# A change to a kernel

A Trainium2 kernel in raw Bass for eight cores. Each change is traced through the code before it is run; then its result is given, and at the end why.

## The inputs

From the reference program:

~~~python
kernel_name = 'mk_conv_preact_d1_conv_nchw192_9b1ea6'
_drawn_inputs = setup_inputs
def setup_inputs(seed: int = 0):
    np.random.seed(seed)
    _w = jnp.asarray
    def _rec_inputs():
        import jax
        import jax.numpy as jnp
        _gk = jax.random.key(seed)
        x = -0.0002221 + 1 * jax.random.normal(jax.random.fold_in(_gk, 1), (2, 192, 256, 256), jnp.float32)
        return x
    x = _rec_inputs()
    def _L0_conv_setup():
        import jax, jax.numpy as jnp
        import numpy as np
        DIM = 192
        HEADS = 8
        EPS = 1e-12
        def _l2norm(t):
            n = jnp.sqrt(jnp.sum(t * t, axis=-1, keepdims=True))
            return t / jnp.maximum(n, EPS)
        key = jax.random.key(seed)
        k1, k2, k3, k4 = jax.random.split(key, 4)
        b, c, h, w = (2, DIM, 256, 256)
        x = jax.random.normal(k1, (b, c, h, w), dtype=jnp.float32)
        qkv_w = jax.random.normal(k2, (3 * c, c), dtype=jnp.float32) * (1.0 / np.sqrt(c))
        dw_w = jax.random.normal(k3, (3 * c, 1, 3, 3), dtype=jnp.float32) * (1.0 / 3.0)
        proj_w = jax.random.normal(k4, (c, c), dtype=jnp.float32) * (1.0 / np.sqrt(c))
        temperature = jnp.ones((HEADS, 1, 1), dtype=jnp.float32)
        return {'x': x, 'qkv_w': qkv_w, 'dw_w': dw_w, 'proj_w': proj_w, 'temperature': temperature}
    _L0_conv_all = _L0_conv_setup()
    _L0_conv_in = {k: v for k, v in _L0_conv_all.items() if k in ('qkv_w', 'dw_w', 'proj_w', 'temperature', )}
    del _L0_conv_all
    return {
        "x": x,
        "L0_conv_qkv_w": _L0_conv_in["qkv_w"],
        "L0_conv_dw_w": _L0_conv_in["dw_w"],
        "L0_conv_proj_w": _L0_conv_in["proj_w"],
        "L0_conv_temperature": _L0_conv_in["temperature"],
    }
def setup_inputs(seed=0):
    import zlib
    import numpy as np
    out = dict(_drawn_inputs(seed))
    spreads = {'L0_conv_temperature': (1.0, 0.2)}
    factors = {}
    for name, (base, spread) in spreads.items():
        noise = np.random.default_rng([zlib.crc32(name.encode()), seed]).standard_normal(out[name].shape)
        drawn = base * np.exp(spread * noise) if base else spread * noise
        out[name] = jnp.asarray(drawn.astype(out[name].dtype))
    for name, factor in factors.items():
        out[name] = (out[name] * factor).astype(out[name].dtype)
    return out
~~~

## The kernel

This version passes the check below. Parts that the changes do not touch are left out, as marked.

~~~python
from contextlib import ExitStack
import numpy as np
from concourse import mybir
ALU = mybir.AluOpType
ACT = mybir.ActivationFunctionType
F32 = mybir.dt.float32
AX_X = mybir.AxisListType.X
CORES = 8
P = 128
BATCH, C, H, W = 2, 192, 256, 256
HEADS, HC = 8, 24
CHUNKS = 8
ROWS1 = H // CHUNKS
ROW_GROUPS, CHUNK_GROUPS = 2, 2
ROWS2 = ROWS1 // ROW_GROUPS
OWN = CHUNKS // CHUNK_GROUPS
REST = C - P
SETS1, SETS2 = ROWS1 + 2, ROWS2 + 2
PAD = W + 2
LQ, LK = HC * OWN, HC * CHUNKS
GROUP = 32
MAIN_HEADS = P // GROUP
EXTRA = GROUP - HC
OUT_COLS = W + W // 2
LATE_HEADS = [6, 7, 4, 5]
# ... lines 26 to 38 left out
BANK = 512
DMA = 16
TAPS = [(dy, dx) for dy in range(3) for dx in range(3)]
LAST = len(TAPS) - 1
CHUNK_HALVES, ROW_PAIRS = "own chunks, others", "even rows, odd rows"
TILES = {"k0": (8, C, None), "q0": (4, 0, None), "k_rest": (4, C + P, CHUNK_HALVES), "q_rest": (4, P, ROW_PAIRS),
         "v0": (8, 2 * C, None), "v_rest": (4, 2 * C + P, CHUNK_HALVES)}
NAMES = list(TILES)
SLOTS = {name: n for name, (n, _, _) in TILES.items()}
STAGE1, STAGE2 = NAMES[:4], NAMES[4:]
FIRST_SLOT = {name: sum(SLOTS[m] for m in NAMES[:i]) for i, name in enumerate(NAMES)}
ALL_SLOTS = sum(SLOTS.values())
QK_SLOTS = sum(SLOTS[m] for m in STAGE1)
USED_BY = {"k0": "v0", "q0": "v_rest"}
RING_OF = {v: k for k, v in USED_BY.items()} | {m: m for m in STAGE1}
DVE_TILES = ["k0", "q0", "k_rest"]
PRODUCTS = {m: 3 if m == "k0" else 2 for m in DVE_TILES + STAGE2}
def products(m, r):
# ... lines 57 to 64 stand in the diff
    return sum(products(m, i) - 1 for i in range(r) if products(m, i)) + n
U_RING = {"k0": 4, "q0": 4, "k_rest": 4, "q_rest": 2}
def u_schedule():
    def fills(g):
        tiles = STAGE2 if g >= SETS1 else ["q_rest"] + DVE_TILES if g % 2 else DVE_TILES
# ... lines 70 to 78 left out
def small_fill_schedule():
    order = []
    for r in range(ROWS1):
        order += [(m, r, j) for m in ("k0", "q0") for j in range(SLOTS[m] // 2)]
        if r % 2 == 0:
            order += [("q_rest", r, j) for j in range(2)]
        order += [("k_rest", r, j) for j in range(2)]
        if r == 1:
            order += [("bias", 0, 0)]
# ... lines 88 to 105 stand in the diff
                     edge_mask_in, out):
    first_fills1, step_fills1, step_fills2 = u_schedule()
    u_order = first_fills1 + sum(step_fills1, []) + sum(step_fills2, [])
    u_index = {f: n for n, f in enumerate(u_order)}
    u_banks = [FIRST_BANKS[n % len(FIRST_BANKS)] if n < len(first_fills1) else n % 2 for n in range(len(u_order))]
    small_index = {f: n for n, f in enumerate(small_fill_schedule())}
    late_index = {f: n for n, f in enumerate(late_schedule())}
    def u_count(g, tile):
        return u_index[g, tile, SLOTS[tile] // 2 - 1] + 1
# ... lines 115 to 120 left out
    with ExitStack() as ctx:
        nc.disable_value_cache = True
        ctx.enter_context(nc.allow_non_contiguous_dma("norms of a few KB are permuted"))
        def sb(name, shape, dt=F32):
            return ctx.enter_context(nc.sbuf_tensor(name, shape, dt))
        def sem(name):
            return ctx.enter_context(nc.semaphore(name))
        w_main, w_rest = sb("w_main", [P, 3 * C]), sb("w_rest", [P, 3 * C])
        taps = sb("taps", [P, len(TILES), 9])
# ... lines 130 to 151 left out
        result = sb("result", [P, 2, OWN, OUT_COLS])
# ... lines 153 to 166 left out
        def conv_of(m, r):
            if m in STAGE1:
                return conv[m][r % 3]
            return conv[m][(r - 1) % 4] if r else conv[RING_OF[m]][(ROWS1 + r) % 3]
# ... lines 171 to 176 left out
        at = u_mem[:, u_start["q_rest"]:u_start["q_rest"] + 2 * CHUNKS * P].rearrange("p (s n) -> p s n", n=P)
        at_main = at[:, 0:CHUNKS]
        at_half = {"rest": at[:, CHUNKS:CHUNKS + OWN], "extra": at[:, CHUNKS + OWN:]}
        attended = [qk_mem[:, n * HEADS * W:(n + 1) * HEADS * W].rearrange("p (b w) -> p b w", b=4) for n in range(2)]
        proj = u_mem[:, u_start["k_rest"]:u_start["k_rest"] + HEADS * C].rearrange("p (h o) -> p h o", h=HEADS)
        v_extra = [u_mem[:, a:a + OWN * W].rearrange("p (s w) -> p s w", w=W)
                   for a in (u_start["k_rest"] + HEADS * C, u_start["k_rest"] + HEADS * C + OWN * W)]
        psum = ctx.enter_context(nc.psum_tensor("psum", [P, 8, BANK], F32))
# ... lines 185 to 192 stand in the diff
        gn_read, gn_step, gn_dve = sem("gn_read"), sem("gn_step"), sem("gn_dve")
        gn_pe, gn_act, bn_folded = sem("gn_pe"), sem("gn_act"), sem("bn_folded")
        weights_scaled, bias_ready, pads_zeroed, diag_made = sem("weights_scaled"), sem("bias_ready"), sem("pads_zeroed"), sem("diag_made")
        x_loaded = [sem("x_loaded0"), sem("x_loaded1")]
        u_ready, u_evac = sem("u_ready"), sem("u_evac")
        product_made = {m: sem(f"product_made_{m}") for m in PRODUCTS}
        product_added = {m: sem(f"product_added_{m}") for m in PRODUCTS}
        taps_done = {m: sem(f"taps_done_{m}") for m in NAMES}
        small_ready, small_evac = sem("small_ready"), sem("small_evac")
        pair_half, pair_ready, pair_evac = sem("pair_half"), sem("pair_ready"), sem("pair_evac")
        squared = sem("squared")
        scores_done = sem("scores_done")
        sums_ready, roots_ready, norms_ready, norm_step = sem("sums_ready"), sem("roots_ready"), sem("norms_ready"), sem("norm_step")
        norms_stored, scales_loaded = sem("norms_stored"), sem("scales_loaded")
# ... lines 207 to 215 stand in the diff
        squares = [(m, r, part) for r in range(ROWS1) for m in STAGE1 if m != "q_rest" or r % 2 == 0 for part in range(SLOTS[m] // 4)]
        squared_at = {square: n + 1 for n, square in enumerate(squares)}
        def used(engine, m, r):
            engine.wait_ge(small_ready, small_index[m, r, SLOTS[m] // 2 - 1 if m != "q_rest" else 1] + 1)
# ... lines 220 to 222 left out
        def _(sp):
            x_gn = x_img.rearrange("c h w -> (c h) w").rearrange("(p r) w -> p r w", p=P)
            def gn_load(k):
                r, n = GN_PARTS[k]
                sp.dma_start(gn_in[k % GN_RING][:, 0:n * W], x_gn[:, r:r + n, :]).then_inc(gn_loaded[k % GN_RING], DMA)
            def load_set(g):
                if g >= 2:
                    sp.wait_ge(u_ready, set_count(g - 2))
# ... lines 231 to 237 left out
            for tile, source in ((group_avg[:, :], group_avg_in), (group_sel[:, :, :], group_sel_in),
                                 (w_main[:, :], w_qkv_t[0:P, :]), (w_rest[0:REST, :], w_qkv_t[P:C, :]),
                                 (w_rest[REST:P, :], w_qkv_t[P:C, :]), (edge_mask[:, :, :], edge_mask_in)):
                sp.dma_start(tile, source).then_inc(consts_loaded, DMA)
            load_set(0)
            for tile, source in ((taps[:, :, :], taps_in), (ident[:, :], ident_in),
                                 (temp[:, :], temperature.partition_broadcast(LQ))):
                sp.dma_start(tile, source).then_inc(late_consts_loaded, DMA)
            load_set(1)
            def copy_input(r):
                sp.dma_start(out[:, r], x_own[:, r]).then_inc(input_copied, DMA)
            for g in range(2, SETS1 + 4):
                load_set(g)
                if g % 2 and 5 <= g < 5 + 2 * ROWS2:
                    copy_input((g - 5) // 2)
            def load_proj():
                sp.wait_ge(taps_done["k_rest"], tap_count("k_rest", ROWS1 - 1, LAST))
# ... lines 255 to 264 stand in the diff
                sp.wait_ge(taps_done["v0"], tap_count("v0", r, LAST))
# ... lines 266 to 278 stand in the diff
                at = FIRST_SLOT
                sp.dma_start(k_norms[0:P, :], inv[:, at["k0"]:at["k0"] + CHUNKS]).then_inc(norms_stored, DMA)
                for half in range(2):
                    sp.dma_start(k_norms[P:C, OWN * half:OWN * (half + 1)],
                                 inv[REST * half:REST * (half + 1), at["k_rest"]:at["k_rest"] + CHUNKS // 2]).then_inc(norms_stored, DMA)
                sp.dma_start(q_norms[0:P, :], inv[:, at["q0"]:at["q0"] + OWN]).then_inc(norms_stored, DMA)
                for n in range(2):
                    sp.dma_start(q_norms[P:C, 2 * n:2 * n + 2],
                                 inv[REST * n:REST * (n + 1), at["q_rest"]:at["q_rest"] + 2]).then_inc(norms_stored, DMA)
                sp.wait_ge(norms_stored, 6 * DMA)
                sp.dma_start(row_scale[:, :], q_norms.rearrange("(h c) s -> (c s) h", h=HEADS)).then_inc(scales_loaded, DMA)
                sp.wait_ge(pair_ready, ROWS1 // 2)
                sp.dma_start(u_mem[0:LQ, u_start["q_rest"]:u_start["q_rest"] + HEADS * LK],
                             k_norms.rearrange("(o c) s -> o (c s)", o=1).partition_broadcast(LQ)).then_inc(scales_loaded, DMA)
            load_proj()
# ... lines 294 to 307 stand in the diff
                pool.wait_ge(product_made[m], made(m, r, n))
                pool.dma_start(conv_of(m, r), product_of[m], accum_op=ALU.add).then_inc(product_added[m], DMA)
            def add_products(tiles, r):
                for n in range(1, max(PRODUCTS[m] for m in tiles)):
                    for m in tiles:
# ... lines 313 to 322 stand in the diff
            for r in range(ROWS1):
                if r + 2 < ROWS1:
                    add_product("k0", r + 2, 2)
                if r % 2 and 1 < r and r + 2 < ROWS1:
                    add_product("q0", r + 2, 1)
                    add_product("k_rest", r + 2, 1)
                if r + 3 < ROWS1:
                    add_product("k0", r + 3, 1)
                if (r % 2 or r == 0) and r + 3 < ROWS1:
# ... lines 332 to 338 stand in the diff
                    pool.wait_ge(logits_ready, 1)
                    pool.memset(at, 0.0).then_inc(at_zeroed, 1)
# ... lines 341 to 346 stand in the diff
            pe.wait_ge(gn_dve, 1)
            pe.matmul(psum[:, 0, 0:2], group_avg[:, :], gn[:, 0:2], start=True, stop=True).then_inc(gn_pe, 1)
            pe.wait_ge(gn_dve, 2)
            pe.matmul(psum[:, 1, 0:2], group_sel[:, 0, :], gn[:, 4:6], start=True, stop=True)
            pe.matmul(psum[:, 1, 2:4], group_sel[:, 1, :], gn[:, 4:6], start=True, stop=True).then_inc(gn_pe, 1)
            for n in range(WARM_UP):
                pe.matmul(psum[:, 7, 0:W], group_avg[:, :], conv_mem[:, 35, :], start=n == 0, stop=n + 1 == WARM_UP)
            pe.wait_ge(gn_dve, 4)
            pe.wait_ge(weights_scaled, 2)
            def biases(tiles, bank, at=0):
                for i, m in enumerate(tiles, at):
                    n, col, halves = TILES[m]
                    rows, parts = (REST, 2) if halves else (P, 1)
                    for half in range(parts):
                        bias = bank[rows * half:rows * (half + 1), i:i + 1]
                        pe.matmul(bias, w_main[:, col:col + rows], gn_shift[:, 0:1], start=True, stop=False)
                        mm = pe.matmul(bias, w_rest[0:REST, col:col + rows], gn_shift[0:REST, 1:2], start=False, stop=True)
# ... lines 364 to 366 left out
            def first_conv(fills):
                for pair in (fills[n:n + 2] for n in range(0, len(fills), 2)):
                    last = []
                    for g, m, j in pair:
                        f = u_index[g, m, j]
                        if g not in seen:
                            seen.add(g)
                            pe.wait_ge(x_loaded[g % 2], DMA * (g // 2 + 1))
                        before = [n for n in range(f) if u_banks[n] == u_banks[f]]
                        if before:
                            pe.wait_ge(u_evac, before[-1] + 1)
                        n, col, halves = TILES[m]
                        bank = psum[:, u_banks[f], :]
                        s = 4 * (j // 2) + j % 2
                        parts = [(bank, P, s, g)]
                        if halves == CHUNK_HALVES:
                            parts = [(bank[REST * half:REST * (half + 1)], REST, OWN * half + s, g) for half in range(2)]
                        elif halves == ROW_PAIRS:
                            parts = [(bank[REST * half:REST * (half + 1)], REST, s, g - 1 + half) for half in range(2)]
                        for to, width, s, x_set in parts:
                            pe.matmul(to, w_main[:, col:col + width], x_ring[:, x_set % 2, s:s + 3:2, :], start=True, stop=False)
                        last.append((parts, col))
                    for parts, col in last:
                        for to, width, s, x_set in parts:
                            rows, slot = slice(REST * (s % 2), REST * (s % 2 + 1)), CHUNKS + s // 2
                            mm = pe.matmul(to, w_rest[rows, col:col + width], x_ring[rows, x_set % 2, slot:slot + 2, :],
                                           start=False, stop=True)
                        mm.then_inc(u_ready, 1)
# ... lines 395 to 428 left out
            def to_pixels(m, r, fills):
                for j in fills:
# ... lines 431 to 434 left out
                    for a in range(4):
# ... lines 436 to 442 left out
                        mm = pe.transpose(to, conv_of(m, r)[:, s, P * half:P * (half + 1)], ident[:, :])
                    mm.then_inc(small_ready, 1)
            def make_scores(r, heads_of=range(HEADS)):
                if 0 in heads_of:
                    pe.wait_ge(small_evac, max(small_index["k_rest", r, 1], small_index["q_rest", r - r % 2, 1]) + 1)
                for h in heads_of:
                    heads = slice(HC * h, HC * (h + 1))
                    for half in range(2):
                        mm = pe.matmul(psum[0:LQ, 4 + h // 2, LK * (h % 2):LK * (h % 2 + 1)],
# ... lines 452 to 477 left out
            biases(STAGE1[1:], psum[:, 3, :], 1).then_inc(gn_pe, 1)
            first_conv(first_fills1[4:])
            pe.wait_ge(bias_ready, 4)
            for r in range(ROWS1):
                if r:
                    by_pixels(r - 1, step_fills1[r])
                else:
                    first_conv(step_fills1[0])
                if r == 0:
                    for part in range(2):
                        convolve_row_pair(r, part)
                if r == 2:
# ... lines 490 to 496 stand in the diff
                pe.wait_ge(at_zeroed, 2)
                by_slot = logits_mem[0:LQ, :].rearrange("p (n s) -> p s n", s=CHUNKS)
                for j in range(4):
                    bank = late_bank(("attn", 0, j))
                    for i in range(OWN):
                        for g in range(4):
# ... lines 503 to 506 left out
                            mm = pe.matmul(bank[GROUP * g:GROUP * (g + 1), LQ * i:LQ * (i + 1)], by_slot[:, s, HC * h:HC * h + GROUP],
                                           ident[0:LQ, 0:LQ], start=True, stop=True)
                            if i == OWN - 1:
                                mm.then_inc(attn_transposed, 1)
            def attend_main(n):
                v0 = conv_of("v0", n)
                pe.wait_ge(taps_done["v0"], tap_count("v0", n, LAST))
                if n == 0:
                    pe.wait_ge(late_evac, 4)
                for s in range(CHUNKS):
                    for j in range(4):
                        f, rows = ("attended", n, j), slice(GROUP * j, GROUP * j + HC)
                        if s == 0:
                            free_late(f)
                        pe.matmul(late_bank(f)[:, 0:W], at_main[rows, s, :], v0[rows, s, :], start=s == 0, stop=s == CHUNKS - 1)
            def attend_half(n, phase):
                data = {"rest": conv_of("v_rest", n), "extra": v_extra[n % 2]}
                if phase == 0:
                    pe.wait_ge(taps_done["v_rest"], tap_count("v_rest", n, LAST))
                    pe.wait_ge(extra_copied[n % 2], EXTRA_COPIES * DMA * (n // 2 + 1))
                else:
                    pe.wait_ge(half_attended, 4 * (n + 1))
                for s in range(OWN):
                    for j in range(4):
                        part = "rest" if (j < 2) == (phase == 0) else "extra"
                        to = j if phase == 0 else (j + 2) % 4
                        rows = slice(GROUP * j, GROUP * j + HC)
                        mm = pe.matmul(late_bank(("attended", n, to))[:, W:2 * W], at_half[part][rows, s, :], data[part][rows, s, :],
                                       start=phase == 0 and s == 0, stop=phase == 1 and s == OWN - 1)
                        if s == OWN - 1:
                            mm.then_inc(attended_made if phase else half_attended, 1)
            def project(n):
                if n == 0:
                    pe.wait_ge(proj_loaded, DMA)
                order = [(h, j, half) for j in range(4) for half, h in enumerate((j, LATE_HEADS[j]))]
                for i, (h, j, half) in enumerate(order):
                    if half == 0:
                        pe.wait_ge(late_evac, late_index["attended", n, j] + 1)
                    for s in range(OWN):
                        f, rows = ("projected", n, s), slice(GROUP * s, GROUP * s + HC)
                        if i == 0:
                            free_late(f)
                        mm = pe.matmul(late_bank(f)[:, 0:W], proj[rows, h, 0:P], attended[n % 2][rows, j, W * half:W * (half + 1)],
                                       start=i == 0, stop=i == HEADS - 1)
                        if i == HEADS - 1:
                            mm.then_inc(projected, 1)
                for i, (h, j, half) in enumerate(order):
                    for s in range(OWN):
                        f, rows = ("projected", n, s), slice(GROUP * s, GROUP * s + HC)
                        for e in range(2):
                            px = W * half + P * e
                            mm = pe.matmul(late_bank(f)[REST * e:REST * (e + 1), W:OUT_COLS], proj[rows, h, P:C],
# ... lines 559 to 636 stand in the diff
                for g, m, j in fills:
                    if g == SETS1 and j == 0:
                        act.wait_ge(bias_ready, 5)
                    if g == 0 and m == STAGE1[1] and j == 0:
                        act.wait_ge(bias_ready, 4)
                    f, t = u_index[g, m, j], g - first_set(m)
                    place = g % 4 if m != "q_rest" else g // 2 % 2
                    if j == 0 and g >= 4:
                        before = g - 4
                        if m == "q_rest":
                            act.wait_ge(pair_ready, (before - 1) // 2 + 1)
                        else:
                            tile, row, rows = (RING_OF[m], before, ROWS1) if before < SETS1 else (m, before - SETS1, ROWS2)
                            if row >= rows:
                                act.wait_ge(taps_done[tile], tap_count(tile, rows - 1, 5 if row == rows else LAST))
                            else:
                                if products(tile, row):
                                    act.wait_ge(product_made[tile], made(tile, row, products(tile, row) - 1))
                                row, k = (row - 1, 5) if products(tile, row) == 3 else (row, 2)
                                act.wait_ge(taps_done[tile], tap_count(tile, row, k))
                    act.wait_ge(u_ready, f + 1)
                    s0 = 4 * (j // 2) + j % 2
                    rows = u[m][:, place, s0:s0 + 3:2, 1:W + 1]
                    bank = psum[:, u_banks[f], :].rearrange("p (s w) -> p s w", s=2)
                    first = 1 if m == "q_rest" else 0
                    if t in (first, (SETS1 if m in STAGE1 else SETS2) - 1):
                        edge = 0 if t == first else 1
                        for s in range(2):
                            slot = FIRST_SLOT[m] + s0 + 2 * s
                            ins = act.activation(rows[:, s], bank[:, s], ACT.Identity, bias=edge_bias[:, edge, slot:slot + 1])
                    else:
                        i = NAMES.index(m)
                        ins = act.activation(rows, bank, ACT.Identity, bias=u_bias[:, i:i + 1])
                    ins.then_inc(u_evac, 1)
            def take_pixels(m, r, fills):
                for j in fills:
# ... lines 673 to 675 left out
                    if m == "k0":
                        to = k_t[:, j // 2, 0:P, 4 * (j % 2):4 * (j % 2 + 1)]
                    elif m == "k_rest":
                        to = k_t[:, j, P:C, :].rearrange("p c (e s) -> p c e s", e=2)
                    elif m == "q0":
                        to = q_t[:, r % 2, j, 0:P, :]
                    else:
                        to = q_t[:, :, j, P:C, :]
# ... lines 684 to 830 left out
            def take_attended(n):
                act.wait_ge(attended_made, 4 * (n + 1))
                if n >= 2:
                    act.wait_ge(projected, 12 * (n - 1))
                for j in range(4):
                    act.activation(attended[n % 2][:, j, :], late_bank(("attended", n, j)), ACT.Identity).then_inc(late_evac, 1)
            def take_out(n):
                if n >= 2:
                    act.wait_ge(out_stored[n % 2], DMA * (n // 2))
                act.wait_ge(projected, 12 * (n + 1))
                for s in range(OWN):
                    act.activation(result[:, n % 2, s, :], late_bank(("projected", n, s))[:, 0:OUT_COLS], ACT.Identity).then_inc(late_evac, 1)
            def exps():
                act.wait_ge(max_ready, 1)
                for h in range(HEADS):
                    ins = act.activation(logits[:, h, :], logits[:, h, :], ACT.Exp, bias=soft[:, 1, h:h + 1],
                                         accum_out=soft[:, 2, h:h + 1])
                ins.then_inc(exps_ready, 1)
# ... lines 849 to 865 stand in the diff
                if not attended_in(r):
                    take_u(sum(parts[1:], []))
                if r == 1:
# ... lines 869 to 886 stand in the diff
                dve.wait_ge(gn_read, parts)
                dve.bn_aggr(gn[:, 0:2], bn_stats[:, 0:6 * chunks]).then_inc(bn_folded, 1)
                dve.wait_ge(bn_folded, 1)
                dve.memset(bn_stats[:, FOLDED:FOLDED + 1], float(BN * chunks)).then_inc(bn_folded, 1)
                dve.tensor_copy(bn_stats[:, FOLDED + 1:FOLDED + 2], gn[:, 0:1]).then_inc(bn_folded, 1)
                dve.tensor_scalar(bn_stats[:, FOLDED + 2:FOLDED + 3], gn[:, 1:2], float(BN * chunks), None, ALU.mult).then_inc(bn_folded, 1)
            at = 0
            for k, (_, n) in enumerate(GN_PARTS):
                dve.wait_ge(gn_loaded[k % GN_RING], DMA * (k // GN_RING + 1))
# ... lines 896 to 931 left out
            def biases(part, bank):
                dve.wait_ge(gn_pe, 3 + part.start)
                dve.tensor_copy(u_bias[:, part], psum[:, bank, part]).then_inc(bias_ready, 1)
# ... lines 935 to 939 left out
            biases(slice(0, 1), 2)
            dve.wait_ge(late_consts_loaded, LATE_CONSTS * DMA)
            i = NAMES.index("q_rest")
            for half in range(2):
                rows = slice(REST * half, REST * (half + 1))
                ins = dve.tensor_tensor(diag[rows, :, :],
                                        ident[rows, rows].rearrange("p (o m) -> p o m", o=1).to_broadcast([REST, len(TAPS), REST]),
# ... lines 947 to 965 stand in the diff
                if k == products(m, r):
                    if k:
                        dve.wait_ge(product_added[m], DMA * added(m, r, k - 1))
                else:
                    dve.wait_ge(taps_done[m], tap_count(m, r, k - 1))
                if dx == 0 and (dy == 2 or r == 0) or (k == products(m, r) and r == 0):
                    dve.wait_ge(u_evac, u_count(g + dy, m))
                i = NAMES.index(m)
                if k == 0:
                    if m in STAGE2:
                        used(dve, RING_OF[m], ROWS1 - 3)
                    dve.tensor_scalar(acc, u[m][:, (g + dy) % 4, :, dx:dx + W], taps[:, i, k:k + 1], None, ALU.mult).then_inc(
# ... lines 978 to 981 left out
            def first_row(tiles, done=0):
                order = [(m, 3 * dy + dx) for dy in range(3) for m in tiles for dx in range(3)]
# ... lines 984 to 1010 left out
            def make_logits():
                dve.wait_ge(scores_done, ROWS1)
                dve.wait_ge(scales_loaded, 2 * DMA)
                small(dve.tensor_tensor(row_scale[:, :], row_scale[:, :], temp[:, :], ALU.mult), soft_step, 1)
                for h in range(HEADS):
                    ins = dve.scalar_tensor_tensor(logits[:, h, :], psum[0:LQ, 4 + h // 2, LK * (h % 2):LK * (h % 2 + 1)],
                                                   row_scale[:, h:h + 1], k_scale[:, h, :], ALU.mult, ALU.mult)
                small(ins, logits_ready, 1)
                small(dve.tensor_reduce(soft[:, 0], logits[:, :, :], AX_X, ALU.max), soft_step, 2)
                dve.tensor_scalar(soft[:, 1], soft[:, 0], -1.0, None, ALU.mult).then_inc(max_ready, 1)
            def divide():
                dve.wait_ge(exps_ready, 1)
                small(dve.reciprocal(soft[:, 3], soft[:, 2]), soft_step, 3)
                dve.tensor_tensor(logits[:, :, :], logits[:, :, :],
# ... lines 1025 to 1044 stand in the diff
def v_channels():
    main = [list(range(HC * h, HC * (h + 1))) for h in range(HEADS)]
    extra = main[4] + main[5]
    parts = [main[h] + extra[EXTRA * n:EXTRA * (n + 1)] for n, h in enumerate((0, 1, 2, 3, 6, 7))]
    return np.array(sum(parts, []))
def edge_masks(order, row_group):
    mask = np.ones((P, 2, ALL_SLOTS), np.float32)
    for m in NAMES:
        first, last = (True, True) if m in STAGE1 else (row_group == 0, row_group == ROW_GROUPS - 1)
        for half in range(2):
# ... lines 1055 to 1089 left out
        rows = np.stack(chunks, axis=2)
        rest = np.concatenate([rows[P:, :, 0::2], rows[P:, :, 1::2]])
# ... lines 1092 to 1115 left out
    for (b, own, r0), result in zip(places, results):
# ... lines 1117 to 1122 left out
~~~

## The check

Each version is built for the chip and then run in the instruction-level simulator with its race detector on. The run must end, and the outputs must be finite and agree with the reference within bounds. A version can fail by a data race, a semaphore race, a deadlock, NaN or inf, wrong values, a read of memory that it has not written, or a refusal by the build. The simulator fills memory that was never written with NaN and refuses most reads of bytes that still belong to an earlier tile.

## Change 1, to the kernel above

~~~diff
--- before.py
+++ after.py
@@ -57,8 +57,6 @@
     return 0 if r == 0 else min(2, PRODUCTS[m]) if r == 1 else PRODUCTS[m]
 def tap_count(m, r, k):
     return sum(len(TAPS) - products(m, n) for n in range(r)) + k - products(m, r) + 1
-def half_taps(m, half, k):
-    return tap_count(m, ROWS2 - 1, k) + half * (len(TAPS) - products(m, ROWS2 - 1))
 def made(m, r, n):
     return sum(products(m, i) for i in range(r)) + n + 1
 def added(m, r, n):
@@ -88,18 +86,21 @@
     return order
 def late_schedule():
     order = [("attn", 0, j) for j in range(4)]
-    for n in range(ROWS2):
+    for n in range(LAST_ROW - 2):
         order += [(what, n, j) for what in ("attended", "projected") for j in range(4)]
+    assert len(order) == END_FIRST
+    for what, n in END_ORDER:
+        order += [(what, n, j) for j in range(4)]
     return order
 FIRST_BANKS = [0, 1, 6, 7]
 WARM_UP = 7
-CAUGHT_UP = ROWS2 - 1
 LAST_ROW = ROWS2 - 1
-LATE_BANKS = 6
+LATE_BANKS, END_BANKS = 6, 8
+END_ORDER = [("attended", LAST_ROW - 2), ("attended", LAST_ROW - 1), ("projected", LAST_ROW - 2), ("projected", LAST_ROW - 1),
+             ("attended", LAST_ROW), ("projected", LAST_ROW)]
+END_FIRST = 4 + 8 * (LAST_ROW - 2)
 def attended_in(r):
-    if r < 2:
-        return []
-    return [r - 2] if r < CAUGHT_UP else [r - 2, r - 1] if r == CAUGHT_UP else [r - 1]
+    return [r - 2] if 2 <= r < LAST_ROW else []
 def parted(r, fills):
     return [fills] if r == 2 else [fills[n:n + 2] for n in range(0, len(fills), 2)]
 def conv_preact_core(nc, x_img, x_k, x_v, x_own, w_qkv_t, taps_in, proj_in, temperature, ident_in, group_avg_in, group_sel_in,
@@ -185,8 +186,8 @@
         def small_bank(f):
             return psum[:, 2 + small_index[f] % 2, :]
         def late_bank(f):
-            if f[:2] == ("projected", LAST_ROW) and f[2] >= 2:
-                return psum[:, f[2] - 2, :]
+            if late_index[f] >= END_FIRST:
+                return psum[:, (late_index[f] - END_FIRST) % END_BANKS, :]
             return psum[:, 2 + late_index[f] % LATE_BANKS, :]
         consts_loaded, late_consts_loaded = sem("consts_loaded"), sem("late_consts_loaded")
         gn_loaded = [sem(f"gn_loaded{q}") for q in range(GN_RING)]
@@ -207,9 +208,10 @@
         logits_ready, max_ready, exps_ready, soft_step, attn_ready = (sem("logits_ready"), sem("max_ready"), sem("exps_ready"),
                                                                      sem("soft_step"), sem("attn_ready"))
         proj_loaded, at_zeroed, attn_transposed = sem("proj_loaded"), sem("at_zeroed"), sem("attn_transposed")
-        extra_copied, last_copied = [sem("extra_copied0"), sem("extra_copied1")], sem("last_copied")
+        extra_copied = [sem("extra_copied0"), sem("extra_copied1")]
         half_attended, attended_made, projected, late_evac = (sem("half_attended"), sem("attended_made"), sem("projected"),
                                                               sem("late_evac"))
+        last_main_evac = sem("last_main_evac")
         input_copied = sem("input_copied")
         out_stored = [sem("out_stored0"), sem("out_stored1")]
         CONSTS, LATE_CONSTS, EXTRA_COPIES = 6, 3, 12
@@ -255,10 +257,10 @@
                 sp.dma_start(proj, proj_in).then_inc(proj_loaded, DMA)
             v0_extra = [((GROUP * j + HC, OWN * half), REST * half + (EXTRA * j if j < 3 else GROUP)) for half in range(2) for j in range(4)]
             v_rest_extra = [((REST * half + GROUP * j + HC, 0), REST * half + GROUP + EXTRA * (j + 1)) for half in range(2) for j in range(2)]
-            def copy_extra(r, tile, sources, copied, px=slice(0, W)):
+            def copy_extra(r, tile, sources, copied):
                 for rows, to in sources:
-                    sp.dma_start(v_extra[r % 2][to:to + EXTRA, :, px],
-                                 conv_of(tile, r)[rows[0]:rows[0] + EXTRA, rows[1]:rows[1] + OWN, px]).then_inc(copied, DMA)
+                    sp.dma_start(v_extra[r % 2][to:to + EXTRA, :, :],
+                                 conv_of(tile, r)[rows[0]:rows[0] + EXTRA, rows[1]:rows[1] + OWN, :]).then_inc(copied, DMA)
             def gather_extra(r):
                 if r >= 2:
                     sp.wait_ge(attended_made, 4 * (r - 1))
@@ -266,13 +268,6 @@
                 copy_extra(r, "v0", v0_extra, extra_copied[r % 2])
                 sp.wait_ge(taps_done["v_rest"], tap_count("v_rest", r, LAST))
                 copy_extra(r, "v_rest", v_rest_extra, extra_copied[r % 2])
-            def gather_last():
-                sp.wait_ge(attended_made, 4 * (LAST_ROW - 1))
-                for e, copied in enumerate((extra_copied[LAST_ROW % 2], last_copied)):
-                    sp.wait_ge(taps_done["v0"], half_taps("v0", e, LAST))
-                    copy_extra(LAST_ROW, "v0", v0_extra, copied, slice(P * e, P * (e + 1)))
-                    sp.wait_ge(taps_done["v_rest"], half_taps("v_rest", e, LAST))
-                    copy_extra(LAST_ROW, "v_rest", v_rest_extra, copied, slice(P * e, P * (e + 1)))
             def store_norms():
                 sp.wait_ge(norms_ready, 1)
                 inv = nrm[:, 3]
@@ -294,14 +289,12 @@
             for r in range(ROWS2 + 1):
                 if r + 4 < SETS2:
                     load_set(SETS1 + r + 4)
-                if r - 1 == LAST_ROW:
-                    gather_last()
-                elif r:
+                if r:
                     gather_extra(r - 1)
                 if r == 1:
                     store_norms()
-            for q in range(2):
-                sp.wait_ge(out_stored[q], DMA * ROWS2 // 2)
+            sp.wait_ge(out_stored[0], DMA * ROWS2 // 2)
+            sp.wait_ge(out_stored[1], DMA * (ROWS2 // 2 + 1))
         @block.gpsimd
         def _(pool):
             def add_product(m, r, n):
@@ -313,10 +306,13 @@
                         if n < products(m, r):
                             add_product(m, r, n)
             def add_out(r):
-                pool.wait_ge(late_evac, late_index["projected", r, 3] + (5 if r == LAST_ROW else 1))
+                pool.wait_ge(late_evac, late_index["projected", r, 3] + 1)
                 if r == 0:
                     pool.wait_ge(input_copied, DMA * ROWS2)
                 pool.dma_start(out[:, r], result[:, r % 2], accum_op=ALU.add).then_inc(out_stored[r % 2], DMA)
+            def add_last(cols):
+                pool.dma_start(out[:, LAST_ROW, :, cols], result[:, LAST_ROW % 2, :, cols], accum_op=ALU.add).then_inc(
+                    out_stored[LAST_ROW % 2], DMA)
             for r in range(1, 3):
                 for m in DVE_TILES:
                     add_product(m, r, 1)
@@ -332,7 +328,7 @@
                     add_product("q0", r + 3, 1)
                     add_product("k_rest", r + 3, 1)
             add_products(STAGE2, 1)
-            for r in range(ROWS2 + 1):
+            for r in range(LAST_ROW):
                 if r + 2 < ROWS2:
                     add_products(STAGE2, r + 2)
                 if r == 1:
@@ -341,6 +337,12 @@
                     pool.memset(logits_mem[0:LQ, HEADS * LK:], 0.0).then_inc(at_zeroed, 1)
                 for n in attended_in(r):
                     add_out(n)
+            for n in (LAST_ROW - 2, LAST_ROW - 1):
+                add_out(n)
+            pool.wait_ge(last_main_evac, OWN)
+            add_last(slice(0, W))
+            pool.wait_ge(late_evac, len(late_index))
+            add_last(slice(W, OUT_COLS))
         @block.tensor
         def _(pe):
             pe.wait_ge(consts_loaded, CONSTS * DMA)
@@ -490,7 +492,12 @@
                     free_small(("bias", 0, 0))
                     biases(STAGE2, small_bank(("bias", 0, 0))).then_inc(small_ready, 1)
             def free_late(f):
-                if late_index[f] >= LATE_BANKS:
+                if late_index[f] >= END_FIRST + END_BANKS // 2:
+                    pe.wait_ge(late_evac, late_index[f] - END_BANKS + 1)
+                elif late_index[f] >= END_FIRST:
+                    pe.wait_ge(u_evac, len(u_order))
+                    pe.wait_ge(late_evac, END_FIRST - 4)
+                elif late_index[f] >= LATE_BANKS:
                     pe.wait_ge(late_evac, late_index[f] - LATE_BANKS + 1)
             def transpose_attn():
                 pe.wait_ge(attn_ready, 1)
@@ -559,78 +566,28 @@
                                            attended[n % 2][rows, j, px:px + P], start=i == 0, stop=i == HEADS - 1)
                             if i == HEADS - 1:
                                 mm.then_inc(projected, 1)
-            def attend_last(e):
-                r, px, late = LAST_ROW, slice(P * e, P * (e + 1)), slice(W + P * e, W + P * (e + 1))
-                v0, v_rest, extra = conv_of("v0", r), conv_of("v_rest", r), v_extra[r % 2]
-                pe.wait_ge(taps_done["v0"], half_taps("v0", e, LAST))
-                for s in range(CHUNKS):
-                    for j in range(4):
-                        f, rows = ("attended", r, j), slice(GROUP * j, GROUP * j + HC)
-                        if s == 0 and e == 0:
-                            free_late(f)
-                        pe.matmul(late_bank(f)[:, px], at_main[rows, s, :], v0[rows, s, px], start=s == 0, stop=s == CHUNKS - 1)
-                pe.wait_ge(taps_done["v_rest"], half_taps("v_rest", e, LAST))
-                if e == 0:
-                    pe.wait_ge(extra_copied[r % 2], EXTRA_COPIES * DMA * (r // 2 + 1))
-                else:
-                    pe.wait_ge(last_copied, EXTRA_COPIES * DMA)
-                for phase in range(2):
-                    if phase:
-                        pe.wait_ge(half_attended, 4 * (r + 1 + e))
-                    for s in range(OWN):
-                        for j in range(4):
-                            rest = (j < 2) == (phase == 0)
-                            to = j if phase == 0 else (j + 2) % 4
-                            rows = slice(GROUP * j, GROUP * j + HC)
-                            mm = pe.matmul(late_bank(("attended", r, to))[:, late], at_half["rest" if rest else "extra"][rows, s, :],
-                                           (v_rest if rest else extra)[rows, s, px], start=phase == 0 and s == 0, stop=phase == 1 and s == OWN - 1)
-                            if s == OWN - 1:
-                                mm.then_inc(attended_made if phase else half_attended, 1)
-            def project_last(e):
-                r = LAST_ROW
-                order = [(h, j, half) for j in range(4) for half, h in enumerate((j, LATE_HEADS[j]))]
-                if e == 0:
-                    pe.wait_ge(u_evac, len(u_order))
-                for i, (h, j, half) in enumerate(order):
-                    if half == 0:
-                        pe.wait_ge(late_evac, late_index["attended", r, j] + 1 + 4 * e)
-                    px = slice(W * half + P * e, W * half + P * (e + 1))
-                    for s in range(OWN):
-                        f, rows = ("projected", r, s), slice(GROUP * s, GROUP * s + HC)
-                        if i == 0 and e == 0 and s < 2:
-                            free_late(f)
-                        mm = pe.matmul(late_bank(f)[:, P * e:P * (e + 1)], proj[rows, h, 0:P], attended[r % 2][rows, j, px],
-                                       start=i == 0, stop=i == HEADS - 1)
-                        if i == HEADS - 1:
-                            mm.then_inc(projected, 1)
-                for i, (h, j, half) in enumerate(order):
-                    px = slice(W * half + P * e, W * half + P * (e + 1))
-                    for s in range(OWN):
-                        f, rows = ("projected", r, s), slice(GROUP * s, GROUP * s + HC)
-                        mm = pe.matmul(late_bank(f)[REST * e:REST * (e + 1), W:OUT_COLS], proj[rows, h, P:C], attended[r % 2][rows, j, px],
-                                       start=i == 0, stop=i == HEADS - 1)
-                        if i == HEADS - 1:
-                            mm.then_inc(projected, 1)
             by_pixels(ROWS1 - 1, step_fills2[0])
-            for r in range(1, ROWS2):
+            for r in range(1, LAST_ROW):
                 parts = parted(r, step_fills2[r])
                 first_conv(sum(parts[0:1], []))
                 if r == 2:
                     transpose_attn()
-                for i, n in enumerate(attended_in(r)):
+                for n in attended_in(r):
                     attend_main(n)
                     attend_half(n, 0)
-                    if i == 0:
-                        first_conv(sum(parts[1:2], []))
+                    first_conv(sum(parts[1:2], []))
                     attend_half(n, 1)
-                    if i == 0:
-                        first_conv(sum(parts[2:], []))
+                    first_conv(sum(parts[2:], []))
                     project(n)
                 if not attended_in(r):
                     first_conv(sum(parts[1:], []))
-            for e in range(2):
-                attend_last(e)
-                project_last(e)
+            for what, n in END_ORDER:
+                if what == "attended":
+                    attend_main(n)
+                    for phase in range(2):
+                        attend_half(n, phase)
+                else:
+                    project(n)
         @block.scalar
         def _(act):
             def take_u(fills):
@@ -849,17 +806,15 @@
             take_step(ROWS1 - 1, step_fills2[0])
             act.wait_ge(sums_ready, 1)
             act.activation(nrm[:, 0], sumsq[:, :], ACT.Sqrt).then_inc(roots_ready, 1)
-            for r in range(1, ROWS2):
+            for r in range(1, LAST_ROW):
                 parts = parted(r, step_fills2[r])
                 take_u(sum(parts[0:1], []))
                 if r == 2:
                     take_attn()
-                for i, n in enumerate(attended_in(r)):
-                    if i == 0:
-                        take_u(sum(parts[1:2], []))
+                for n in attended_in(r):
+                    take_u(sum(parts[1:2], []))
                     take_attended(n)
-                    if i == 0:
-                        take_u(sum(parts[2:], []))
+                    take_u(sum(parts[2:], []))
                     if r == 2:
                         begin_products(STAGE2, r + 2)
                     take_out(n)
@@ -869,18 +824,20 @@
                     exps()
                 if r != 2 and r + 2 < ROWS2:
                     begin_products(STAGE2, r + 2)
-            r = LAST_ROW
-            act.wait_ge(projected, 12 * (r - 1))
-            for e in range(2):
-                act.wait_ge(attended_made, 4 * (r + 1 + e))
-                for j in range(4):
-                    act.activation(attended[r % 2][:, j, :].rearrange("p (b e w) -> p b e w", b=2, e=2)[:, :, e],
-                                   late_bank(("attended", r, j)).rearrange("p (b e w) -> p b e w", b=2, e=2)[:, :, e],
-                                   ACT.Identity).then_inc(late_evac, 1)
-            act.wait_ge(out_stored[r % 2], DMA * (r // 2))
-            act.wait_ge(projected, 12 * r + 16)
+            for what, n in END_ORDER[:-1]:
+                if what == "attended":
+                    take_attended(n)
+                else:
+                    take_out(n)
+            act.wait_ge(out_stored[LAST_ROW % 2], DMA * (LAST_ROW // 2))
+            act.wait_ge(projected, 12 * LAST_ROW + OWN)
             for s in range(2):
-                act.activation(result[:, r % 2, s, :], late_bank(("projected", r, s))[:, 0:OUT_COLS], ACT.Identity).then_inc(late_evac, 1)
+                act.activation(result[:, LAST_ROW % 2, s, 0:W], late_bank(("projected", LAST_ROW, s))[:, 0:W], ACT.Identity).then_inc(
+                    last_main_evac, 1)
+            act.wait_ge(projected, 12 * ROWS2)
+            for s in range(2):
+                act.activation(result[:, LAST_ROW % 2, s, W:OUT_COLS], late_bank(("projected", LAST_ROW, s))[:, W:OUT_COLS],
+                               ACT.Identity).then_inc(late_evac, 1)
         @block.vector
         def _(dve):
             def fold(parts, chunks):
@@ -947,19 +904,6 @@
                                         taps[rows, i, :].rearrange("p (k o) -> p k o", o=1).to_broadcast([REST, len(TAPS), REST]),
                                         ALU.mult)
             ins.then_inc(diag_made, 1)
-            def half_tap(m, half, k):
-                g, (dy, dx), first = SETS1 + LAST_ROW, TAPS[k], products(m, LAST_ROW)
-                px = slice(P * half, P * (half + 1))
-                acc = conv_of(m, LAST_ROW)[:, :, px]
-                if k > first:
-                    dve.wait_ge(taps_done[m], half_taps(m, half, k - 1))
-                elif half == 0:
-                    dve.wait_ge(product_added[m], DMA * added(m, LAST_ROW, k - 1))
-                if dx == 0 and dy == 2:
-                    dve.wait_ge(u_evac, u_count(g + dy, m))
-                i = NAMES.index(m)
-                dve.scalar_tensor_tensor(acc, u[m][:, (g + dy) % 4, :, dx + P * half:dx + P * (half + 1)], taps[:, i, k:k + 1], acc, ALU.mult,
-                                         ALU.add).then_inc(taps_done[m], 1)
             def tap(m, r, k):
                 g, (dy, dx) = first_set(m) + r, TAPS[k]
                 acc = conv_of(m, r)
@@ -1025,20 +969,20 @@
                                   soft[:, 3].rearrange("p (h o) -> p h o", o=1).to_broadcast([LQ, HEADS, LK]), ALU.mult).then_inc(attn_ready, 1)
             later = {(1, 3): sum_squares, (1, 4): norms, (2, 2): make_logits, (2, 6): divide}
             first_row(STAGE2)
-            for r in range(1, LAST_ROW):
+            for r in range(1, ROWS2):
                 order = [(m, k) for k in range(len(TAPS)) for m in STAGE2 if k >= products(m, r)]
                 for m, k in order:
                     tap(m, r, k)
                     if m == STAGE2[-1] and (r, k) in later:
                         later[r, k]()
-            for half in range(2):
-                for k in range(products("v0", LAST_ROW), len(TAPS)):
-                    for m in STAGE2:
-                        half_tap(m, half, k)
             dve.wait_ge(out_stored[LAST_ROW % 2], DMA * (LAST_ROW // 2))
-            dve.wait_ge(projected, 12 * LAST_ROW + 16)
+            dve.wait_ge(projected, 12 * LAST_ROW + OWN)
             for s in range(2, OWN):
-                dve.tensor_copy(result[:, LAST_ROW % 2, s, :], late_bank(("projected", LAST_ROW, s))[:, 0:OUT_COLS]).then_inc(late_evac, 1)
+                dve.tensor_copy(result[:, LAST_ROW % 2, s, 0:W], late_bank(("projected", LAST_ROW, s))[:, 0:W]).then_inc(last_main_evac, 1)
+            dve.wait_ge(projected, 12 * ROWS2)
+            for s in range(2, OWN):
+                dve.tensor_copy(result[:, LAST_ROW % 2, s, W:OUT_COLS], late_bank(("projected", LAST_ROW, s))[:, W:OUT_COLS]).then_inc(
+                    late_evac, 1)
 def chunk_order(group):
     own = list(range(OWN * group, OWN * (group + 1)))
     return own + [s for s in range(CHUNKS) if s not in own]
~~~

### Trace

1. Hunks in order.
- `half_taps` is removed, so `taps_done` counts are per row only.
- `late_schedule` now lists rows 0..12, then `END_ORDER`. `END_BANKS = 8`, `END_FIRST` is new, and `attended_in(r)` covers r = 2..14.
- `late_bank` uses all eight PSUM banks from `END_FIRST` on.
- `last_copied` goes and `last_main_evac` comes.
- SP: `gather_last` goes and row 15 uses `gather_extra`. The last `out_stored[1]` wait grows by one DMA.
- Pool: `add_last` stores row 15 in two column parts.
- PE: `free_late` gets two new branches, `attend_last` and `project_last` go, and `END_ORDER` drives the tail.
- ACT: the tail follows `END_ORDER`, and row 15 is read out in two parts.
- DVE: row 15 uses plain `tap`, and slots 2 and 3 are read out in two parts.

2. Indices. ROWS2 = 16 and LAST_ROW = 15, so `END_FIRST` = 4 + 8·13 = 108. The list before the assert holds 4 + 13·8 = 108, so the assert holds. The tail is attended 13 = 108..111, attended 14 = 112..115, projected 13 = 116..119, projected 14 = 120..123, attended 15 = 124..127, projected 15 = 128..131. Total 132. Their banks are 0-3, 4-7, 0-3, 4-7, 0-3, 4-7.

3. Is each bank free at its first write in the tail? Row 12 has attended 100..103 and projected 104..107. With `2 + late_index[f] % LATE_BANKS`, 102 and 103 sit in banks 2 and 3, and 104..107 in banks 4..7.
- Attended 13 waits `late_evac` >= 104, which covers 102 and 103. It also waits `u_evac` >= `len(u_order)`, which covers banks 0 and 1.
- Attended 14 waits 105..108, which is projected 12 read out of banks 4..7.
- Projected 13 waits 109..112; projected 14 waits 113..116; attended 15 waits 117..120; projected 15 waits 121..124. Each is the bank's previous tenant.
All increments up to 128 come from ACT in index order. Bank reuse closes.

4. Can `pe.wait_ge(u_evac, len(u_order))` hang, since the PE and ACT loops now stop at r = 14 and skip `step_fills2[15]`? The body of `u_schedule` is left out. Slices such as `sum(parts[0:1], [])` tolerate an empty step, and both engines drop the same step. The printed lines show no missing fill, so no finding rests on this.

5. Tail order and deadlock. PE runs attend 13, attend 14, project 13, project 14, attend 15, project 15. ACT runs take_attended 13 and 14, take_out 13 and 14, take_attended 15.
- `take_attended(14)` waits `projected` >= 12·13, rows 0..12, already issued by PE. `take_attended(15)` waits 168, rows 0..13, so `attended[1]` is no longer being read by project 13.
- `gather_extra(15)` waits `attended_made` >= 56, rows 0..13. It makes 8 + 4 = 12 copies, which matches `EXTRA_COPIES`.
- `attend_half` phase 1 waits `half_attended` 4·(n+1). Each row's phase 0 adds 4, so 64 arrives for row 15.
No cycle appears.

6. Counts at the end. `last_main_evac` gets 2 from ACT and 2 from DVE, equal to `OWN` = 4. `late_evac` reaches 128 after attended 15, then 2 + 2, equal to 132. DVE's increments need `projected` >= 192, past every PE wait on `late_evac`. `out_stored[1]` gets rows 1..13 (7 DMAs) plus two `add_last`, 9·16 = 144 = `DMA * (ROWS2 // 2 + 1)`. The reuse wait of 112 can be met only by rows 1..13, since the row 15 stores come after it. Pool's row loop still reaches `add_products(STAGE2, 15)` at r = 13 and adds rows 0..12; rows 13 and 14 follow. The two `add_last` DMAs touch columns 0:256 and 256:384, so they do not overlap.

7. DVE row 15 now calls `tap` like every earlier row, so `tap_count("v0", 15, LAST)` is what attend 15 and `gather_extra(15)` wait for. `begin_products` last acts at r = 13 for row 15, as r + 2 < 16 requires. This closes.

8. The early main read. `project(15)` first accumulates columns 0:W of the four banks, with `projected` += 1 per slot at i == HEADS - 1: four increments, taking the count from 180 to 184. It then runs 8·4·2 = 64 matmuls into `late_bank(f)[REST * e:REST * (e + 1), W:OUT_COLS]`, adding eight more, to 192.
ACT waits `act.wait_ge(projected, 12 * LAST_ROW + OWN)`, which is 184, and reads `late_bank(("projected", LAST_ROW, s))[:, 0:W]` for s = 0, 1, banks 4 and 5. DVE waits the same 184 and reads banks 6 and 7.
Does anything keep PE out of those banks during the reads? The second loop of `project` has no wait, and PE never waits on `last_main_evac`; only Pool does. At 184 PE goes straight on to write columns 256..383 of banks 4..7.

9. Are disjoint columns enough? The bank is 512 fp32 wide, so 0:256 and 256:384 lie in the same bank. The reads cover all 128 partitions, and the writes with e = 0 and 1 cover partitions 0..63 and 64..127, so every quadrant is shared. The Trainium skill's PSUM page states that a TensorE write and a ScalarE or VectorE access to one bank and quadrant at once collide, disjoint columns included, and that guarding must be by bank and quadrant, not by address. So the conflict stands.

10. Does the removed code have this overlap? It waited `12 * r + 16`, all of the row's matmuls, before any read of the projected banks. For its half-row attended reads, `project_last(0)` waited on the `late_evac` of all four banks before `attend_last(1)` wrote them again. Likewise `take_out` waits for all 12 increments. The early read is therefore new. ACT and DVE use different banks from each other, so that pair is clean.

11. Second reads. After `projected` >= 192 PE has nothing left to write, so columns W:OUT_COLS are read cleanly. The SBUF destinations in `result[:, 1]` are disjoint by columns and guarded by `out_stored[1]` >= 112.

12. Weighing. Indices, bank reuse, buffer reuse and totals close. The fault is at the very end: ACT and DVE read banks 4..7 from count 184 while PE writes the same banks and quadrants with no order between them. The addresses differ, so the values alone would not show it, but the bank conflict follows on any schedule where the reads start promptly. The forecast is a PSUM bank conflict; the remaining doubt is whether the race detector works by bank or only by bytes.

Verdict before the run: it fails with a data race (chance of passing: 24 in 100).

### Result

The version failed with a data race.

~~~text
PsumBankConflict: PSUM bank conflict (core 0): DVE READ(psum) and the earlier PE WRITE(psum) both use PSUM bank 6, partitions 0-31, and nothing orders them: the earlier instruction is PE instruction #5945 and engine DVE is only synchronized with PE instructions through #5932.
Prior Instruction I-7997 :  PE Matmult out=[dt.float32@psum_set+3328:[[4096, 64], [1, 128]]] in=[dt.float32@qk_mem_set+395520:[[6144, 24], [1, 128]], dt.float32@u_mem_set+1202528:[[18576, 24], [1, 64]]] start_tensor_calc=False stop_tensor_calc=False tile_size=(32, 64) tile_position=(64, 0) 
Current Instruction I-14048 : DVE TensorCopy wait:S[projected]>=184 out=[dt.float32@result_set+2304:[[3072, 128], [1, 256]]] in=[dt.float32@psum_set+3072:[[4096, 128], [1, 256]]]  update:S[last_main_evac]++1
  F
~~~

## Trying a fix

Steps 8 and 9 found this: DVE's `tensor_copy` at `projected` >= 184 reads bank 6, ordered only through PE #5932, the last counted main matmul, while #5945 writes column 256 there. ACT repeats it; row 15's second part needs other banks, and attended 15's are free.

~~~diff
--- before.py
+++ after.py
@@ -190,4 +190,6 @@
                 return psum[:, (late_index[f] - END_FIRST) % END_BANKS, :]
             return psum[:, 2 + late_index[f] % LATE_BANKS, :]
+        def rest_bank(n, s):
+            return late_bank(("attended" if n == LAST_ROW else "projected", n, s))
         consts_loaded, late_consts_loaded = sem("consts_loaded"), sem("late_consts_loaded")
         gn_loaded = [sem(f"gn_loaded{q}") for q in range(GN_RING)]
@@ -563,5 +565,5 @@
                         for e in range(2):
                             px = W * half + P * e
-                            mm = pe.matmul(late_bank(f)[REST * e:REST * (e + 1), W:OUT_COLS], proj[rows, h, P:C],
+                            mm = pe.matmul(rest_bank(n, s)[REST * e:REST * (e + 1), W:OUT_COLS], proj[rows, h, P:C],
                                            attended[n % 2][rows, j, px:px + P], start=i == 0, stop=i == HEADS - 1)
                             if i == HEADS - 1:
@@ -837,5 +839,5 @@
             act.wait_ge(projected, 12 * ROWS2)
             for s in range(2):
-                act.activation(result[:, LAST_ROW % 2, s, W:OUT_COLS], late_bank(("projected", LAST_ROW, s))[:, W:OUT_COLS],
+                act.activation(result[:, LAST_ROW % 2, s, W:OUT_COLS], rest_bank(LAST_ROW, s)[:, W:OUT_COLS],
                                ACT.Identity).then_inc(late_evac, 1)
         @block.vector
@@ -982,5 +984,5 @@
             dve.wait_ge(projected, 12 * ROWS2)
             for s in range(2, OWN):
-                dve.tensor_copy(result[:, LAST_ROW % 2, s, W:OUT_COLS], late_bank(("projected", LAST_ROW, s))[:, W:OUT_COLS]).then_inc(
+                dve.tensor_copy(result[:, LAST_ROW % 2, s, W:OUT_COLS], rest_bank(LAST_ROW, s)[:, W:OUT_COLS]).then_inc(
                     late_evac, 1)
 def chunk_order(group):
~~~

The early reads stay on banks 4 to 7, while the second loop of `project(15)` writes banks 0 to 3. Before that loop PE has waited for `late_evac` >= 128, so ACT has finished reading attended 15 there. Each row tile keeps a bank of its own, counts are unchanged, and both second reads wait for 192. The remaining risk is a later fault in the last stores that the conflict hid. Chance of passing: 90 in 100.

The patched version passed the check.

The run confirms that reads and writes in separate banks clear the conflict; it was in the simulator, not on a chip. The patch cures the fault: the reads at 184 stay in banks 4 to 7, and row 15's remaining columns go to banks 0 to 3, evacuated by count 128. It gives up neither the early read nor the two-part store. No other printed place needs the same mend. Neither the PE hunk nor the reader hunks were run alone. Other banks are not the only cure, as "needs other banks" above suggests: a PE wait for `last_main_evac` >= `OWN` before the second loop of `project(15)` would also order the accesses, but it was not run.

## Why change 1 failed

The deciding rule is on the Trainium skill's PSUM page: guard by bank and quadrant, because disjoint columns still collide. Before the change, the wait for `12 * r + 16` put every matmul of the row ahead of the first read of the projected banks. On a chip the fault would do harm too if the accesses overlap in time: that page reports wrong read data and an error status.

The trace in hindsight. Steps 8 and 9 decided it, and they hold. Step 12's remark that the values alone would not show the fault does not carry over to a chip, where the PSUM page reports wrong read data. Recounted: 4 + 8·13 = 108, 132 entries in all, 12·15 + 4 = 184, 9·16 = 144. Step 4 rests on the mostly left-out `u_schedule`, and step 7 on the left-out `begin_products`; step 3's count leans on the left-out `take_attn`. The first result settles step 12's doubt: for these two engines' accesses to PSUM the checker works by bank and partitions, not by bytes. The pass of the patched version shows no second fault behind the conflict. It also covers the ACT pair, which the message did not name.

To carry over. When a PSUM readout is split so that its first part starts before the matmuls of the second part, check that the later matmuls write other banks or other quadrants, or that they wait for the first reads; disjoint columns of one bank do not suffice.
